# First full version of a fused cross-attention and routed/shared-expert FFN kernel in raw Bass with hand-placed semaphores

A Trainium2 kernel in raw Bass, reviewed for correctness before it was run.

## The reference

~~~python
import numpy as np
import jax
import jax.numpy as jnp
def _softmax(x, axis=-1):
    return jax.nn.softmax(x, axis=axis)
def _gelu(x):
    return jax.nn.gelu(x, approximate=True)
def _silu(x):
    return jax.nn.silu(x)
def _sigmoid(x):
    return jax.nn.sigmoid(x)
def _layernorm(x, axis=-1, eps=1e-05):
    m = jnp.mean(x, axis=axis, keepdims=True)
    v = jnp.var(x, axis=axis, keepdims=True)
    return (x - m) / jnp.sqrt(v + eps)
def _scatter_add(tgt, idx, src, axis=0):
    return tgt.at[idx].add(src)
def _segment_sum(src, seg, n):
    return jax.ops.segment_sum(src, seg, n)
kernel_name = 'mk_xattn_ffn_d1_seqx_r4_9e4585'
def setup_inputs(seed: int=0):
    np.random.seed(seed)
    _w = jnp.asarray
    def _rec_inputs():
        import jax
        import jax.numpy as jnp
        _rk = jax.random.key(seed)
        x = 7.22e-05 + 1 * jax.random.normal(jax.random.fold_in(_rk, 1), (4, 512, 512), jnp.float32)
        _lenS = 512 - jax.random.randint(jax.random.fold_in(_rk, 7), (4,), 0, max(1, 512 // 4) + 1, jnp.int32)
        _lenS2 = 512 - jax.random.randint(jax.random.fold_in(_rk, 8), (4,), 0, max(1, 512 // 4) + 1, jnp.int32)
        _ctx_1024P = jax.random.normal(jax.random.fold_in(_rk, 11), (4, 16, 256), jnp.float32)
        _ctx_1024c = jax.random.dirichlet(jax.random.fold_in(_rk, 511), 0.3 * jnp.ones((16,), jnp.float32), (4, 512))
        _ctx_1024t = jnp.einsum('bsk,bkd->bsd', _ctx_1024c, _ctx_1024P)
        _ctx_1024t = _ctx_1024t * jax.lax.rsqrt(jnp.mean(jnp.square(_ctx_1024t)) + 1e-12) * 0.953939
        ctx_1024 = 2.81802e-05 + 1.00001 * (_ctx_1024t + 0.3 * jax.random.normal(jax.random.fold_in(_rk, 611), (4, 512, 256), jnp.float32))
        return (x, ctx_1024)
    x, ctx_1024 = _rec_inputs()
    def _L0_xattn_setup():
        import jax, jax.numpy as jnp
        import numpy as np
        key = jax.random.key(seed)
        ks = jax.random.split(key, 6)
        B, L, N, C, D = (8, 128, 512, 256, 128)
        return {'teacher_logits': jax.random.normal(ks[0], (B, L, N), dtype=jnp.float32), 'teacher_features': jax.random.normal(ks[1], (B, N, C), dtype=jnp.float32), 'Wq': jax.random.normal(ks[2], (D, C), dtype=jnp.float32) * (1.0 / np.sqrt(C)), 'bq': jnp.zeros((D,), dtype=jnp.float32), 'Wk': jax.random.normal(ks[3], (D, C), dtype=jnp.float32) * (1.0 / np.sqrt(C)), 'bk': jnp.zeros((D,), dtype=jnp.float32)}
    _L0_xattn_all = _L0_xattn_setup()
    _L0_xattn_in = {k: v for k, v in _L0_xattn_all.items() if k in ('Wq', 'bq', 'Wk', 'bk')}
    del _L0_xattn_all
    def _L0_ffn_setup():
        import jax, jax.numpy as jnp
        import numpy as np
        NUM_EXPERTS = 8
        TOP_K = 2
        ROUTE_SCALE = 1.0
        DIM = 512
        HIDDEN = 256
        BATCH, SEQ = (4, 128)
        def _moe(x, gate, expert_bias, w1, w2, w3, shared_w1, shared_w2, shared_w3):
            bs, slen, dim = x.shape
            xt = x.reshape(-1, dim)
            scores = jax.nn.sigmoid((xt @ gate.T).astype(jnp.float32))
            _, sel = jax.lax.top_k(scores + expert_bias[None, :], TOP_K)
            top_scores = jnp.take_along_axis(scores, sel, axis=1) * ROUTE_SCALE
            flat_sel = sel.reshape(-1)
            order = jnp.argsort(flat_sel, stable=True)
            scores_sorted = top_scores.reshape(-1)[order]
            token_idx = order // TOP_K
            expert_ids = flat_sel[order]
            routed = xt[token_idx]
            routed = (routed.astype(jnp.float32) * scores_sorted[:, None]).astype(x.dtype)
            xb = routed.astype(jnp.bfloat16)
            out_r = jnp.zeros_like(routed)
            for e in range(NUM_EXPERTS):
                w1e = w1[e].astype(jnp.bfloat16)
                w2e = w2[e].astype(jnp.bfloat16)
                w3e = w3[e].astype(jnp.bfloat16)
                h = jax.nn.silu(xb @ w1e.T) * (xb @ w3e.T)
                oe = (h @ w2e.T).astype(routed.dtype)
                out_r = out_r + jnp.where((expert_ids == e)[:, None], oe, 0.0)
            hs = jax.nn.silu(xt @ shared_w1.T) * (xt @ shared_w3.T)
            out = hs @ shared_w2.T
            out = out.at[token_idx].add(out_r)
            return out.reshape(bs, slen, dim)
        key = jax.random.key(seed)
        ks = jax.random.split(key, 9)
        s = 0.02
        return {'x': jax.random.normal(ks[0], (BATCH, SEQ, DIM), jnp.float32), 'gate': jax.random.normal(ks[1], (NUM_EXPERTS, DIM), jnp.float32) * s, 'expert_bias': jnp.zeros((NUM_EXPERTS,), jnp.float32), 'w1': jax.random.normal(ks[2], (NUM_EXPERTS, HIDDEN, DIM), jnp.float32) * s, 'w2': jax.random.normal(ks[3], (NUM_EXPERTS, DIM, HIDDEN), jnp.float32) * s, 'w3': jax.random.normal(ks[4], (NUM_EXPERTS, HIDDEN, DIM), jnp.float32) * s, 'shared_w1': jax.random.normal(ks[5], (HIDDEN, DIM), jnp.float32) * s, 'shared_w2': jax.random.normal(ks[6], (DIM, HIDDEN), jnp.float32) * s, 'shared_w3': jax.random.normal(ks[7], (HIDDEN, DIM), jnp.float32) * s}
    _L0_ffn_all = _L0_ffn_setup()
    _L0_ffn_in = {k: v for k, v in _L0_ffn_all.items() if k in ('gate', 'expert_bias', 'w1', 'w2', 'w3', 'shared_w1', 'shared_w2', 'shared_w3')}
    del _L0_ffn_all
    return {'x': x, 'ctx_1024': ctx_1024, 'L0_xattn_Wq': _L0_xattn_in['Wq'], 'L0_xattn_bq': _L0_xattn_in['bq'], 'L0_xattn_Wk': _L0_xattn_in['Wk'], 'L0_xattn_bk': _L0_xattn_in['bk'], 'L0_ffn_gate': _L0_ffn_in['gate'], 'L0_ffn_expert_bias': _L0_ffn_in['expert_bias'], 'L0_ffn_w1': _L0_ffn_in['w1'], 'L0_ffn_w2': _L0_ffn_in['w2'], 'L0_ffn_w3': _L0_ffn_in['w3'], 'L0_ffn_shared_w1': _L0_ffn_in['shared_w1'], 'L0_ffn_shared_w2': _L0_ffn_in['shared_w2'], 'L0_ffn_shared_w3': _L0_ffn_in['shared_w3']}
def reference(x, ctx_1024, L0_xattn_Wq, L0_xattn_bq, L0_xattn_Wk, L0_xattn_bk, L0_ffn_gate, L0_ffn_expert_bias, L0_ffn_w1, L0_ffn_w2, L0_ffn_w3, L0_ffn_shared_w1, L0_ffn_shared_w2, L0_ffn_shared_w3):
    import jax
    import jax.numpy as jnp
    def _L0_xattn_ref(teacher_logits, teacher_features, Wq, bq, Wk, bk):
        import jax, jax.numpy as jnp
        import numpy as np
        query = jnp.einsum('bnc,dc->bnd', teacher_features, Wq) + bq
        key = jnp.einsum('bnc,dc->bnd', teacher_features, Wk) + bk
        energy = jnp.einsum('bnd,bmd->bnm', query, key)
        attention = jax.nn.softmax(energy, axis=-1)
        x_m = jnp.einsum('bln,bmn->blm', teacher_logits, attention)
        return x_m
    def _L0_ffn_ref(x, gate, expert_bias, w1, w2, w3, shared_w1, shared_w2, shared_w3):
        import jax, jax.numpy as jnp
        import numpy as np
        NUM_EXPERTS = 8
        TOP_K = 2
        ROUTE_SCALE = 1.0
        DIM = 512
        HIDDEN = 256
        BATCH, SEQ = (4, 128)
        def _moe(x, gate, expert_bias, w1, w2, w3, shared_w1, shared_w2, shared_w3):
            bs, slen, dim = x.shape
            xt = x.reshape(-1, dim)
            scores = jax.nn.sigmoid((xt @ gate.T).astype(jnp.float32))
            _, sel = jax.lax.top_k(scores + expert_bias[None, :], TOP_K)
            top_scores = jnp.take_along_axis(scores, sel, axis=1) * ROUTE_SCALE
            flat_sel = sel.reshape(-1)
            order = jnp.argsort(flat_sel, stable=True)
            scores_sorted = top_scores.reshape(-1)[order]
            token_idx = order // TOP_K
            expert_ids = flat_sel[order]
            routed = xt[token_idx]
            routed = (routed.astype(jnp.float32) * scores_sorted[:, None]).astype(x.dtype)
            xb = routed.astype(jnp.bfloat16)
            out_r = jnp.zeros_like(routed)
            for e in range(NUM_EXPERTS):
                w1e = w1[e].astype(jnp.bfloat16)
                w2e = w2[e].astype(jnp.bfloat16)
                w3e = w3[e].astype(jnp.bfloat16)
                h = jax.nn.silu(xb @ w1e.T) * (xb @ w3e.T)
                oe = (h @ w2e.T).astype(routed.dtype)
                out_r = out_r + jnp.where((expert_ids == e)[:, None], oe, 0.0)
            hs = jax.nn.silu(xt @ shared_w1.T) * (xt @ shared_w3.T)
            out = hs @ shared_w2.T
            out = out.at[token_idx].add(out_r)
            return out.reshape(bs, slen, dim)
        return _moe(x, gate, expert_bias, w1, w2, w3, shared_w1, shared_w2, shared_w3)
    x = x + _L0_xattn_ref(_layernorm(x, axis=-1), ctx_1024, L0_xattn_Wq, L0_xattn_bq, L0_xattn_Wk, L0_xattn_bk)
    x = x + _L0_ffn_ref(_layernorm(x, axis=-1), L0_ffn_gate, L0_ffn_expert_bias, L0_ffn_w1, L0_ffn_w2, L0_ffn_w3, L0_ffn_shared_w1, L0_ffn_shared_w2, L0_ffn_shared_w3)
    return x
_drawn_inputs = setup_inputs
def setup_inputs(seed=0):
    import zlib
    import numpy as np
    out = dict(_drawn_inputs(seed))
    spreads = {'L0_xattn_bq': (0.0, 0.1), 'L0_xattn_bk': (0.0, 2.0), 'L0_ffn_expert_bias': (0.0, 0.717)}
    factors = {'L0_ffn_gate': 5.204,
     'L0_ffn_w1': 4.066,
     'L0_ffn_w2': 4.052,
     'L0_ffn_w3': 4.052,
     'L0_ffn_shared_w1': 4.24,
     'L0_ffn_shared_w2': 4.122,
     'L0_ffn_shared_w3': 4.159}
    for name, (base, spread) in spreads.items():
        noise = np.random.default_rng([zlib.crc32(name.encode()), seed]).standard_normal(out[name].shape)
        drawn = base * np.exp(spread * noise) if base else spread * noise
        out[name] = jnp.asarray(drawn.astype(out[name].dtype))
    for name, factor in factors.items():
        out[name] = (out[name] * factor).astype(out[name].dtype)
    return out
~~~

## The kernel

A first version; none has passed the check yet.

The kernel computes LayerNorm-folded cross-attention for four batches in a software pipeline over all five engines. It then routes every token to two of eight experts by scattering scaled rows into 128-row slots in DRAM. A rolled loop over 39 slot tiles runs transpose, up, SiLU gate, down and store with two-deep rings. Half of the shared expert runs before that loop to cover the scatter, and half runs after it to cover the gathers that bring the routed rows back.

~~~python
from contextlib import ExitStack
import concourse.bass as bass
from concourse import mybir
F32 = mybir.dt.float32
BF16 = mybir.dt.bfloat16
I32 = mybir.dt.int32
U32 = mybir.dt.uint32
ALU = mybir.AluOpType
ACT = mybir.ActivationFunctionType
AX_X = mybir.AxisListType.X
P = 128
def build(nc, x, x_t, ctx_t, wq_t, wk_t, bq, bk, gate_t, bias, w13_t, w2_t, sw13_t, sw2_t, out):
    B, L, N = x.shape
    C = ctx_t.shape[1]
    D = wq_t.shape[1]
    E = w13_t.shape[0]
    HID = w2_t.shape[1]
    T = L // P
    G = B * T
    NC = N // P
    CC = C // P
    HC = HID // P
    TOPK = 2
    TILES = G * TOPK + E - 1
    EPS = 1e-5
    assert N == 512 and L == 512 and D == P and 2 * HID == 512
    x_rows = x.rearrange("b (t p) n -> b p t n", p=P)
    out_rows = out.rearrange("b (t p) n -> p (b t) n", p=P)
    xt_rows = x_t.rearrange("b (c p) l -> b p c l", p=P)
    ctx_rows = ctx_t.rearrange("b (c p) l -> b p c l", p=P)
    slots_x = nc.dram_tensor("slots_x", (TILES * P, N), BF16, kind="Internal").ap()
    slots_y = nc.dram_tensor("slots_y", (TILES * P, N), BF16, kind="Internal").ap()
    with ExitStack() as ctx:
        def sb(name, shape, dt=F32):
            return ctx.enter_context(nc.sbuf_tensor(name, shape, dt))
        def sem(name):
            return ctx.enter_context(nc.semaphore(name))
        x_sb = sb("x_sb", [P, G, N])
        ctx_sb = sb("ctx_sb", [P, CC, L])
        xt_sb = sb("xt_sb", [P, 2, NC, L])
        qk_sb = sb("qk_sb", [P, 2, L])
        p_sb = sb("p_sb", [P, 2, T, L])
        pt_sb = sb("pt_sb", [P, NC, L])
        xn_sb = sb("xn_sb", [P, T, N])
        xnt_sb = sb("xnt_sb", [P, NC, G * P])
        xs_sb = sb("xs_sb", [P, TOPK, G, N], BF16)
        w13_sb = sb("w13_sb", [P, E, NC, 2 * HID], BF16)
        w2_sb = sb("w2_sb", [P, E, HC, N], BF16)
        wqk_sb = sb("wqk_sb", [P, 2, CC, D])
        bqk_sb = sb("bqk_sb", [P, 2])
        gate_sb = sb("gate_sb", [P, NC, E])
        bias_sb = sb("bias_sb", [P, E])
        ident_f = sb("ident_f", [P, P])
        ident_b = sb("ident_b", [P, P], BF16)
        before_b = sb("before_b", [P, P], BF16)
        ones_b = sb("ones_b", [P, P], BF16)
        iota_e = sb("iota_e", [P, E])
        iota_t = sb("iota_t", [P, TILES])
        ones8 = sb("ones8", [P, E])
        negmax = sb("negmax", [P, G])
        rowsum = sb("rowsum", [P, G])
        rinv = sb("rinv", [P, G])
        stat6 = sb("stat6", [P, 2, T, 6])
        stat1 = sb("stat1", [P, G, 2])
        stat2 = sb("stat2", [P, G, 2])
        var1 = sb("var1", [P, G])
        var2 = sb("var2", [P, G])
        mhalf = sb("mhalf", [P, T])
        rstd1 = sb("rstd1", [P, G])
        shift1 = sb("shift1", [P, G])
        rstd2 = sb("rstd2", [P, G])
        shift2 = sb("shift2", [P, G])
        expz = sb("expz", [P, T, E])
        score = sb("score", [P, T, E])
        biased = sb("biased", [P, T, E])
        top8 = sb("top8", [P, T, 8])
        idx8 = sb("idx8", [P, T, 8], U32)
        idxf = sb("idxf", [P, T, 8])
        tmp_e = sb("tmp_e", [P, TOPK, T, E])
        onehot = sb("onehot", [P, TOPK, G, E])
        chosen = sb("chosen", [P, G + 1, E], BF16)
        topscore = sb("topscore", [P, TOPK, G])
        count_i = sb("count_i", [P, E], I32)
        tiles_i = sb("tiles_i", [P, E], I32)
        tiles_f = sb("tiles_f", [P, E])
        ends = sb("ends", [P, E])
        base = sb("base", [P, E])
        slot_i = sb("slot_i", [P, TOPK, G], I32)
        table_i = sb("table_i", [P, TILES], I32)
        sw13_sb = xt_sb[:, 0, :, :]
        sw2_sb = ctx_sb[:, :, :]
        sg_sb = p_sb[:, 0, 0:2, :]
        sh_sb = p_sb[:, 1, :, :].rearrange("p (r m) l -> p r m l", r=2)
        RING = 2
        xe_sb = xt_sb[:, 1, 0, :].bitcast(BF16).rearrange("p (r n) -> p r n", r=2)
        xet_sb = xt_sb[:, 1, 1, :].bitcast(BF16).rearrange("p (r n) -> p r n", r=2)
        ge_sb = xt_sb[:, 1, 2, :].rearrange("p (r n) -> p r n", r=2)
        he_sb = xt_sb[:, 1, 3, 0:256].bitcast(BF16).rearrange("p (r n) -> p r n", r=2)
        het_sb = xt_sb[:, 1, 3, 256:512].bitcast(BF16).rearrange("p (r n) -> p r n", r=2)
        ye_sb = qk_sb[:, 0, :].bitcast(BF16).rearrange("p (r n) -> p r n", r=2)
        zero_b = xn_sb[:, 0, 0:N // 2].bitcast(BF16)
        all_tmp = qk_sb[:, 1, 0:TOPK * G * E].rearrange("p (k g e) -> p k g e", k=TOPK, e=E)
        pos = qk_sb[:, 1, TOPK * G * E:(TOPK + 1) * G * E].rearrange("p (g e) -> p g e", e=E)
        table_f = qk_sb[:, 1, 384:384 + 2 * TILES].rearrange("p (r t) -> p r t", r=2)
        slot_f = qk_sb[:, 1, 480:480 + TOPK * G].rearrange("p (k g) -> p k g", k=TOPK)
        yg_sb = xs_sb
        bank = [ctx.enter_context(nc.psum_tensor(f"bank{i}", [P, 512], F32)) for i in range(8)]
        S = bank[0:3]
        TR = bank[3:5]
        O = bank[5:7]
        GB = bank[7]
        SU = [bank[0:2], bank[3:5]]
        SY = bank[5:7]
        XE = bank[0:2]
        HE = bank[2:4]
        HT = [bank[4], bank[7]]
        YE = bank[5:7]
        wqk_in, small_in, zero_out, sw_in = (sem(n) for n in ("wqk_in", "small_in", "zero_out", "sw_in"))
        ctx_in = sem("ctx_in")
        xt_in = [sem(f"xt_in{i}") for i in range(2)]
        x_in = [sem(f"x_in{i}") for i in range(B)]
        w_in = sem("w_in")
        const_made, ident_made, zero_made = sem("const_made"), sem("ident_made"), sem("zero_made")
        proj_done, qk_ready, e_done = sem("proj_done"), sem("qk_ready"), sem("e_done")
        max_ready, exp_done, rinv_ready, pn_ready = (sem(n) for n in ("max_ready", "exp_done", "rinv_ready", "pn_ready"))
        tr_done = [sem(f"tr_done{i}") for i in range(2)]
        tr_out = [sem(f"tr_out{i}") for i in range(2)]
        pv_done, ln1_ready, xshift_ready, x1_ready, ln2_ready, xn_ready = (
            sem(n) for n in ("pv_done", "ln1_ready", "xshift_ready", "x1_ready", "ln2_ready", "xn_ready"))
        gate_done, expz_ready, top_ready = sem("gate_done"), sem("expz_ready"), sem("top_ready")
        xs_ready = [sem(f"xs_ready{k}") for k in range(TOPK)]
        dve_step = sem("dve_step")
        var1_ready, rstd1_ready, var2_ready, rstd2_ready = (
            sem(n) for n in ("var1_ready", "rstd1_ready", "var2_ready", "rstd2_ready"))
        rank_done, slots_ready, scattered = sem("rank_done"), sem("slots_ready"), sem("scattered")
        su_done, sg_ready, sh_ready, sd_done, sy_added = (
            sem(n) for n in ("su_done", "sg_ready", "sh_ready", "sd_done", "sy_added"))
        xe_in = [sem(f"xe_in{i}") for i in range(RING)]
        ye_out = [sem(f"ye_out{i}") for i in range(RING)]
        xtr_done, xet_ready, up_done, ge_ready, he_ready, htr_done, het_ready, down_done, ye_ready = (
            sem(n) for n in ("xtr_done", "xet_ready", "up_done", "ge_ready", "he_ready", "htr_done",
                             "het_ready", "down_done", "ye_ready"))
        gathered = [sem(f"gathered{g}") for g in range(G)]
        y_added, final_ready, stored = sem("y_added"), sem("final_ready"), sem("stored")
        def group_p(b):
            return 0 if b == 0 else 2 * b - 1
        def group_x(b):
            return min(2 * b + 2, 2 * B - 1)
        def used(group, t):
            return group * (T // 2) + t // 2 + 1
        block = ctx.enter_context(nc.Block())
        @block.sync
        def _(sp):
            sp.dma_start(wqk_sb[:, 0, :, :], wq_t.rearrange("(c p) d -> p c d", p=P)).then_inc(wqk_in, 16)
            sp.dma_start(wqk_sb[:, 1, :, :], wk_t.rearrange("(c p) d -> p c d", p=P)).then_inc(wqk_in, 16)
            sp.dma_start(bqk_sb[:, 0:1], bq).then_inc(wqk_in, 16)
            sp.dma_start(bqk_sb[:, 1:2], bk).then_inc(wqk_in, 16)
            def load_batch(b):
                if b >= 1:
                    sp.wait_ge(proj_done, 2 * b)
                sp.dma_start(ctx_sb[:, :, :], ctx_rows[b]).then_inc(ctx_in, 16)
                sp.dma_start(x_sb[:, b * T:(b + 1) * T, :], x_rows[b]).then_inc(x_in[b], 16)
                if b >= 2:
                    sp.wait_ge(pv_done, T * (b - 2) + T)
                sp.dma_start(xt_sb[:, b % 2, :, :], xt_rows[b]).then_inc(xt_in[b % 2], 16)
            load_batch(0)
            sp.dma_start(gate_sb[:, :, :], gate_t.rearrange("(c p) e -> p c e", p=P)).then_inc(small_in, 16)
            sp.dma_start(bias_sb[:, :], bias).then_inc(small_in, 16)
            load_batch(1)
            sp.wait_ge(zero_made, 1)
            sp.dma_start(slots_x.rearrange("(t p) n -> p t n", p=P),
                         zero_b.unsqueeze(1).broadcast_to([P, TILES, N])).then_inc(zero_out, 16)
            load_batch(2)
            load_batch(3)
            sp.wait_ge(proj_done, 2 * B)
            sp.dma_start(sw2_sb, sw2_t.rearrange("(c p) n -> p c n", p=P)).then_inc(sw_in, 16)
            sp.wait_ge(pv_done, T * (B - 1))
            sp.dma_start(sw13_sb, sw13_t.rearrange("(c p) n -> p c n", p=P)).then_inc(sw_in, 16)
            def load_tile(i, r):
                sp.dma_start(xe_sb[:, r, :], slots_x[bass.ds(i * P, P), :]).then_inc(xe_in[r], 16)
            def store_tile(i, r):
                sp.wait_ge(ye_ready, i + 1)
                sp.dma_start(slots_y[bass.ds(i * P, P), :], ye_sb[:, r, :]).then_inc(ye_out[r], 16)
            sp.wait_ge(pv_done, T * B)
            sp.wait_ge(scattered, 16 * TOPK * G)
            load_tile(0, 0)
            load_tile(1, 1)
            with sp.Fori(0, TILES - 3, 2) as i:
                for r in range(2):
                    sp.wait_ge(xtr_done, i + (r + 1))
                    load_tile(i + (r + 2), r)
                    store_tile(i + r, r)
            i = TILES - 3
            sp.wait_ge(xtr_done, i + 1)
            load_tile(i + 2, 0)
            for r in range(3):
                store_tile(i + r, r % 2)
            for g in range(G):
                sp.wait_ge(final_ready, g + 1)
                sp.dma_start(out_rows[:, g, :], x_sb[:, g, :]).then_inc(stored, 16)
            sp.wait_ge(stored, 16 * G)
        @block.gpsimd
        def _(pool):
            nc.gpsimd.memset(xn_sb[:, 0, 0:N // 2], 0.0).then_inc(zero_made, 1)
            nc.gpsimd.memset(ident_f[:, :], 0.0).then_inc(const_made, 1)
            nc.gpsimd.memset(ident_b[:, :], 0.0).then_inc(const_made, 1)
            nc.gpsimd.memset(ones_b[:, :], 1.0).then_inc(const_made, 1)
            nc.gpsimd.memset(ones8[:, :], 1.0).then_inc(const_made, 1)
            nc.gpsimd.memset(mhalf[:, :], -0.5).then_inc(const_made, 1)
            nc.gpsimd.memset(chosen[:, :, :], 0.0).then_inc(const_made, 1)
            nc.gpsimd.iota(iota_e[:, :], [[1, E]], base=0, channel_multiplier=0,
                           allow_small_or_imprecise_dtypes=True).then_inc(const_made, 1)
            nc.gpsimd.iota(iota_t[:, :], [[1, TILES]], base=0, channel_multiplier=0,
                           allow_small_or_imprecise_dtypes=True).then_inc(const_made, 1)
            pool.wait_ge(const_made, 8)
            nc.gpsimd.affine_select(out=ident_f[:, :], in_=ident_f[:, :], compare_op=ALU.not_equal, fill=1.0,
                                    base=0, pattern=[[-1, P]], channel_multiplier=1).then_inc(ident_made, 1)
            nc.gpsimd.affine_select(out=ident_b[:, :], in_=ident_b[:, :], compare_op=ALU.not_equal, fill=1.0,
                                    base=0, pattern=[[-1, P]], channel_multiplier=1).then_inc(ident_made, 1)
            nc.gpsimd.affine_select(out=before_b[:, :], in_=ones_b[:, :], compare_op=ALU.is_gt, fill=0.0,
                                    base=0, pattern=[[1, P]], channel_multiplier=-1).then_inc(ident_made, 1)
            def load_experts(lo, hi):
                for e in range(lo, hi):
                    pool.dma_start(w13_sb[:, e, :, :], w13_t[e].rearrange("(c p) n -> p c n", p=P)).then_inc(w_in, 16)
                    pool.dma_start(w2_sb[:, e, :, :], w2_t[e].rearrange("(c p) n -> p c n", p=P)).then_inc(w_in, 16)
            def rstd(b, var, var_ready, out_, out_ready):
                g = slice(b * T, (b + 1) * T)
                pool.wait_ge(var_ready, b + 1)
                nc.gpsimd.tensor_tensor(out_[:, g], var[:, g], mhalf[:, :], ALU.pow).then_inc(out_ready, 1)
            def shift_x(b):
                pool.wait_ge(ln1_ready, b + 1)
                for t in range(T):
                    g = b * T + t
                    nc.gpsimd.tensor_scalar(x_sb[:, g, :], x_sb[:, g, :], shift1[:, g:g + 1], 1.0,
                                            ALU.add, ALU.mult).then_inc(xshift_ready, 1)
            def normalise(b):
                pool.wait_ge(rinv_ready, b + 1)
                for t in range(T):
                    g = b * T + t
                    nc.gpsimd.tensor_scalar(p_sb[:, b % 2, t, :], p_sb[:, b % 2, t, :], rinv[:, g:g + 1], 1.0,
                                            ALU.mult, ALU.mult).then_inc(pn_ready, 1)
            def scale_rows(b):
                pool.wait_ge(top_ready, b + 1)
                for t in range(T):
                    g = b * T + t
                    nc.gpsimd.tensor_scalar(xs_sb[:, 0, g, :], xn_sb[:, t, :], topscore[:, 0, g:g + 1], 1.0,
                                            ALU.mult, ALU.mult).then_inc(xs_ready[0], 1)
            rstd(0, var1, var1_ready, rstd1, rstd1_ready)
            normalise(0)
            shift_x(0)
            for j in range(B):
                load_experts(2 * j, 2 * j + 2)
                if j + 1 < B:
                    rstd(j + 1, var1, var1_ready, rstd1, rstd1_ready)
                    normalise(j + 1)
                    shift_x(j + 1)
                if j >= 1:
                    scale_rows(j - 1)
                rstd(j, var2, var2_ready, rstd2, rstd2_ready)
            scale_rows(B - 1)
            pool.wait_ge(slots_ready, 1)
            pool.wait_ge(zero_out, 16)
            pool.wait_ge(xs_ready[0], G)
            pool.wait_ge(xs_ready[1], G)
            for g in range(G):
                for k in range(TOPK):
                    pool.indirect_dma_start(
                        out=slots_x, out_offset=bass.IndirectOffsetOnAxis(ap=slot_i[:, k, g:g + 1], axis=0),
                        in_=xs_sb[:, k, g, :], in_offset=None).then_inc(scattered, 16)
            pool.wait_ge(scattered, 16 * TOPK * G)
            pool.wait_ge(ye_out[0], 16 * ((TILES + 1) // 2))
            pool.wait_ge(ye_out[1], 16 * (TILES // 2))
            for g in range(G):
                for k in range(TOPK):
                    pool.indirect_dma_start(
                        out=yg_sb[:, k, g, :], out_offset=None,
                        in_=slots_y, in_offset=bass.IndirectOffsetOnAxis(ap=slot_i[:, k, g:g + 1], axis=0),
                    ).then_inc(gathered[g], 16)
        @block.scalar
        def _(act):
            def project_out(b):
                for i in range(2):
                    act.wait_ge(proj_done, 2 * b + i + 1)
                    if b >= 1:
                        act.wait_ge(e_done, T * b)
                    nc.scalar.activation(qk_sb[:, i, :], S[i][:, :], ACT.Identity,
                                         bias=bqk_sb[:, i:i + 1]).then_inc(qk_ready, 1)
            def exps(b):
                for t in range(T):
                    g = b * T + t
                    act.wait_ge(max_ready, g + 1)
                    if b >= 2 and t == 0:
                        for i in range(2):
                            act.wait_ge(tr_done[i], used(group_p(b - 2), T - 1))
                    nc.scalar.activation(p_sb[:, b % 2, t, :], S[(2 + t) % 3][:, :], ACT.Exp,
                                         bias=negmax[:, g:g + 1],
                                         accum_out=rowsum[:, g:g + 1]).then_inc(exp_done, 1)
            def p_out(b):
                if b >= 1:
                    act.wait_ge(pv_done, T * b)
                for t in range(0, T, 2):
                    act.wait_ge(tr_done[0], used(group_p(b), t))
                    nc.scalar.activation(pt_sb[:, :, t * P:(t + 1) * P],
                                         TR[0][:, :].rearrange("p (c m) -> p c m", c=NC), ACT.Copy).then_inc(tr_out[0], 1)
            def x_out(b):
                for t in range(0, T, 2):
                    g = b * T + t
                    act.wait_ge(tr_done[0], used(group_x(b), t))
                    nc.scalar.activation(xnt_sb[:, :, g * P:(g + 1) * P],
                                         TR[0][:, :].rearrange("p (c m) -> p c m", c=NC), ACT.Copy).then_inc(tr_out[0], 1)
            def gate_exp(b):
                act.wait_ge(gate_done, b + 1)
                if b >= 1:
                    act.wait_ge(top_ready, b)
                nc.scalar.activation(expz[:, :, :], GB[:, 0:T * E].rearrange("p (t e) -> p t e", e=E), ACT.Exp,
                                     scale=-1.0).then_inc(expz_ready, 1)
            def ln2(b):
                for t in range(T):
                    g = b * T + t
                    act.wait_ge(ln2_ready, b + 1)
                    if g == 0:
                        act.wait_ge(zero_out, 16)
                    if b >= 1 and t == 0:
                        for i in range(2):
                            act.wait_ge(tr_done[i], used(group_x(b - 1), T - 1))
                        act.wait_ge(xs_ready[0], T * b)
                        act.wait_ge(xs_ready[1], T * b)
                    nc.scalar.activation(xn_sb[:, t, :], x_sb[:, g, :], ACT.Identity,
                                         bias=shift2[:, g:g + 1], scale=rstd2[:, g:g + 1]).then_inc(xn_ready, 1)
            act.wait_ge(wqk_in, 64)
            project_out(0)
            exps(0)
            for j in range(B + 1):
                if j + 1 < B:
                    project_out(j + 1)
                    exps(j + 1)
                if j < B:
                    p_out(j)
                if j >= 1:
                    x_out(j - 1)
                    gate_exp(j - 1)
                if j < B:
                    ln2(j)
            def shared_silu(b):
                for m in range(HC):
                    n = HC * b + m
                    act.wait_ge(su_done, n + 1)
                    if n >= 2:
                        act.wait_ge(sh_ready, n - 1)
                    nc.scalar.activation(sg_sb[:, n % 2, :], SU[n % 2][0][:, :], ACT.Silu).then_inc(sg_ready, 1)
            for b in range(B // 2):
                shared_silu(b)
            def silu(i, r):
                act.wait_ge(up_done, i + 1)
                nc.scalar.activation(ge_sb[:, r, :], HE[r][:, 0:HID], ACT.Silu).then_inc(ge_ready, 1)
            def het_out(i, r):
                act.wait_ge(htr_done, i + 1)
                nc.scalar.activation(het_sb[:, r, :], HT[r][:, 0:HID // 2].bitcast(BF16), ACT.Copy).then_inc(het_ready, 1)
            def ye_copy(i, r, first=False):
                act.wait_ge(down_done, i + 1)
                if not first:
                    act.wait_ge(ye_out[r], (i + (2 - r)) // 2 * 16 if isinstance(i, int) else i * 8)
                nc.scalar.activation(ye_sb[:, r, :], YE[r][:, :], ACT.Copy).then_inc(ye_ready, 1)
            silu(0, 0)
            for i in range(2):
                silu(i + 1, (i + 1) % 2)
                het_out(i, i % 2)
                ye_copy(i, i % 2, first=True)
            with act.Fori(2, TILES - 1, 2) as i:
                for r in range(2):
                    silu(i + (r + 1), (r + 1) % 2)
                    het_out(i + r, r)
                    act.wait_ge(down_done, i + (r + 1))
                    act.wait_ge(ye_out[r], i * 8)
                    nc.scalar.activation(ye_sb[:, r, :], YE[r][:, :], ACT.Copy).then_inc(ye_ready, 1)
            i = TILES - 1
            het_out(i, 0)
            ye_copy(i, 0)
            for b in range(B // 2, B):
                shared_silu(b)
        @block.vector
        def _(dve):
            steps = [0]
            def step(ins):
                steps[0] += 1
                ins.then_inc(dve_step, 1)
                dve.wait_ge(dve_step, steps[0])
            def ln1(b):
                dve.wait_ge(x_in[b], 16)
                for t in range(T):
                    ins = nc.vector.bn_stats(stat6[:, 0, t, :], x_sb[:, b * T + t, :])
                step(ins)
                for t in range(T):
                    ins = nc.vector.bn_aggr(stat1[:, b * T + t, :], stat6[:, 0, t, :])
                step(ins)
                g = slice(b * T, (b + 1) * T)
                nc.vector.tensor_scalar(var1[:, g], stat1[:, g, 1], EPS, None, ALU.add).then_inc(var1_ready, 1)
                dve.wait_ge(rstd1_ready, b + 1)
                nc.vector.scalar_tensor_tensor(shift1[:, g], stat1[:, g, 0], -1.0, rstd1[:, g], ALU.mult,
                                               ALU.mult).then_inc(ln1_ready, 1)
            def maxes(b):
                for t in range(T):
                    g = b * T + t
                    dve.wait_ge(e_done, g + 1)
                    nc.vector.reduce_max(negmax[:, g:g + 1], S[(2 + t) % 3][:, :], AX_X, negate=True).then_inc(max_ready, 1)
            def sums(b):
                dve.wait_ge(exp_done, T * (b + 1))
                g = slice(b * T, (b + 1) * T)
                nc.vector.reciprocal(rinv[:, g], rowsum[:, g]).then_inc(rinv_ready, 1)
            def p_out(b):
                if b >= 1:
                    dve.wait_ge(pv_done, T * b)
                for t in range(1, T, 2):
                    dve.wait_ge(tr_done[1], used(group_p(b), t))
                    nc.vector.tensor_copy(pt_sb[:, :, t * P:(t + 1) * P],
                                          TR[1][:, :].rearrange("p (c m) -> p c m", c=NC)).then_inc(tr_out[1], 1)
            def x_out(b):
                for t in range(1, T, 2):
                    g = b * T + t
                    dve.wait_ge(tr_done[1], used(group_x(b), t))
                    nc.vector.tensor_copy(xnt_sb[:, :, g * P:(g + 1) * P],
                                          TR[1][:, :].rearrange("p (c m) -> p c m", c=NC)).then_inc(tr_out[1], 1)
            def top2(b):
                g = slice(b * T, (b + 1) * T)
                dve.wait_ge(expz_ready, b + 1)
                if b == 0:
                    dve.wait_ge(small_in, 32)
                    dve.wait_ge(const_made, 8)
                step(nc.vector.tensor_scalar(expz[:, :, :], expz[:, :, :], 1.0, None, ALU.add))
                step(nc.vector.reciprocal(score[:, :, :], expz[:, :, :]))
                step(nc.vector.tensor_tensor(biased[:, :, :], score[:, :, :],
                                             bias_sb[:, :].unsqueeze(1).broadcast_to([P, T, E]), ALU.add))
                for t in range(T):
                    ins = nc.vector.max(top8[:, t, :], biased[:, t, :])
                step(ins)
                for t in range(T):
                    ins = nc.vector.max_index(idx8[:, t, :], top8[:, t, :], biased[:, t, :])
                step(ins)
                step(nc.vector.tensor_copy(idxf[:, :, :], idx8[:, :, :]))
                for k in range(TOPK):
                    ins = nc.vector.tensor_tensor(onehot[:, k, g, :], iota_e[:, :].unsqueeze(1).broadcast_to([P, T, E]),
                                                  idxf[:, :, k:k + 1].broadcast_to([P, T, E]), ALU.is_equal)
                step(ins)
                nc.vector.tensor_tensor(chosen[:, g, :], onehot[:, 0, g, :], onehot[:, 1, g, :], ALU.add)
                step(nc.vector.tensor_tensor(tmp_e[:, :, :, :], onehot[:, :, g, :],
                                             score[:, :, :].unsqueeze(1).broadcast_to([P, TOPK, T, E]), ALU.mult))
                nc.vector.tensor_reduce(topscore[:, :, g], tmp_e[:, :, :, :], AX_X, ALU.add).then_inc(top_ready, 1)
            def scale_rows(b):
                dve.wait_ge(top_ready, b + 1)
                for t in range(T):
                    g = b * T + t
                    nc.vector.tensor_scalar(xs_sb[:, 1, g, :], xn_sb[:, t, :], topscore[:, 1, g:g + 1], None,
                                            ALU.mult).then_inc(xs_ready[1], 1)
            def x1(b):
                for t in range(T):
                    g = b * T + t
                    dve.wait_ge(xshift_ready, g + 1)
                    dve.wait_ge(pv_done, g + 1)
                    nc.vector.scalar_tensor_tensor(x_sb[:, g, :], O[t % 2][:, :], rstd1[:, g:g + 1], x_sb[:, g, :],
                                                   ALU.mult, ALU.add).then_inc(x1_ready, 1)
                    dve.wait_ge(x1_ready, g + 1)
                    step(nc.vector.bn_stats(stat6[:, 1, t, :], x_sb[:, g, :]))
                    step(nc.vector.bn_aggr(stat2[:, g, :], stat6[:, 1, t, :]))
                g = slice(b * T, (b + 1) * T)
                nc.vector.tensor_scalar(var2[:, g], stat2[:, g, 1], EPS, None, ALU.add).then_inc(var2_ready, 1)
                dve.wait_ge(rstd2_ready, b + 1)
                nc.vector.scalar_tensor_tensor(shift2[:, g], stat2[:, g, 0], -1.0, rstd2[:, g],
                                               ALU.mult, ALU.mult).then_inc(ln2_ready, 1)
            ln1(0)
            maxes(0)
            sums(0)
            for j in range(B + 1):
                if j + 1 < B:
                    ln1(j + 1)
                    maxes(j + 1)
                if j < B:
                    p_out(j)
                if j + 1 < B:
                    sums(j + 1)
                if j >= 1:
                    x_out(j - 1)
                    top2(j - 1)
                    scale_rows(j - 1)
                if j < B:
                    x1(j)
            dve.wait_ge(rank_done, 1)
            step(nc.vector.tensor_scalar(count_i[:, :], GB[:, G * E:(G + 1) * E], float(P - 1), None, ALU.add))
            step(nc.vector.tensor_scalar(tiles_i[:, :], count_i[:, :], P.bit_length() - 1, None,
                                         ALU.logical_shift_right))
            step(nc.vector.tensor_copy(tiles_f[:, :], tiles_i[:, :]))
            step(nc.vector.tensor_tensor_scan(ends[:, :], ones8[:, :], tiles_f[:, :], 0.0, ALU.mult, ALU.add))
            step(nc.vector.tensor_tensor(base[:, :], ends[:, :], tiles_f[:, :], ALU.subtract))
            step(nc.vector.scalar_tensor_tensor(
                pos, base[:, :].unsqueeze(1).broadcast_to([P, G, E]), float(P),
                GB[:, 0:G * E].rearrange("p (g e) -> p g e", e=E), ALU.mult, ALU.add))
            step(nc.vector.tensor_tensor(all_tmp, onehot[:, :, :, :],
                                         pos.unsqueeze(1).broadcast_to([P, TOPK, G, E]), ALU.mult))
            step(nc.vector.tensor_reduce(slot_f[:, :, :], all_tmp, AX_X, ALU.add))
            nc.vector.tensor_copy(slot_i[:, :, :], slot_f[:, :, :]).then_inc(slots_ready, 1)
            step(nc.vector.tensor_scalar(table_f[:, 0, :], iota_t[:, :], ends[:, 0:1], None, ALU.is_ge))
            for e in range(1, E - 1):
                step(nc.vector.scalar_tensor_tensor(table_f[:, e % 2, :], iota_t[:, :], ends[:, e:e + 1],
                                                    table_f[:, (e + 1) % 2, :], ALU.is_ge, ALU.add))
            nc.vector.tensor_copy(table_i[:, :], table_f[:, (E - 2) % 2, :]).then_inc(slots_ready, 1)
            def shared_gate(b):
                for m in range(HC):
                    n = HC * b + m
                    dve.wait_ge(sg_ready, n + 1)
                    if b >= 2 and m == 0:
                        dve.wait_ge(sd_done, T * (b - 1))
                    nc.vector.tensor_tensor(sh_sb[:, b % 2, m, :], sg_sb[:, n % 2, :], SU[n % 2][1][:, :],
                                            ALU.mult).then_inc(sh_ready, 1)
            def shared_add(b):
                for t in range(T):
                    g = b * T + t
                    dve.wait_ge(sd_done, g + 1)
                    nc.vector.tensor_tensor(x_sb[:, g, :], x_sb[:, g, :], SY[t % 2][:, :], ALU.add).then_inc(sy_added, 1)
            for b in range(B // 2):
                shared_gate(b)
                if b >= 1:
                    shared_add(b - 1)
            shared_add(B // 2 - 1)
            def xet_out(i, r):
                dve.wait_ge(xtr_done, i + 1)
                nc.vector.tensor_copy(xet_sb[:, r, :], XE[r][:, 0:N // 2].bitcast(BF16)).then_inc(xet_ready, 1)
            def gated(i, r):
                dve.wait_ge(ge_ready, i + 1)
                nc.vector.tensor_tensor(he_sb[:, r, :], ge_sb[:, r, :], HE[r][:, HID:2 * HID],
                                        ALU.mult).then_inc(he_ready, 1)
            xet_out(0, 0)
            xet_out(1, 1)
            gated(0, 0)
            with dve.Fori(0, TILES - 3, 2) as i:
                for r in range(2):
                    xet_out(i + (r + 2), r)
                    gated(i + (r + 1), (r + 1) % 2)
            xet_out(TILES - 1, 0)
            gated(TILES - 2, 1)
            gated(TILES - 1, 0)
            for b in range(B // 2, B):
                shared_gate(b)
                if b > B // 2:
                    shared_add(b - 1)
            shared_add(B - 1)
            for g in range(G):
                dve.wait_ge(gathered[g], 32)
                dve.wait_ge(sy_added, g + 1)
                nc.vector.tensor_tensor(x_sb[:, g, :], x_sb[:, g, :], yg_sb[:, 0, g, :], ALU.add).then_inc(y_added, 1)
                dve.wait_ge(y_added, g + 1)
                nc.vector.tensor_tensor(x_sb[:, g, :], x_sb[:, g, :], yg_sb[:, 1, g, :], ALU.add).then_inc(final_ready, 1)
        @block.tensor
        def _(pe):
            def project(b):
                pe.wait_ge(ctx_in, 16 * (b + 1))
                for i in range(2):
                    if b >= 1:
                        pe.wait_ge(exp_done, T * (b - 1) + 2 + i)
                    for c in range(CC):
                        mm = nc.tensor.matmul(S[i][:, :], wqk_sb[:, i, c, :], ctx_sb[:, c, :],
                                              start=(c == 0), stop=(c == CC - 1))
                    mm.then_inc(proj_done, 1)
            def energies(b):
                pe.wait_ge(qk_ready, 2 * b + 2)
                for t in range(T):
                    g = b * T + t
                    if g >= 3 and t == 0:
                        pe.wait_ge(exp_done, T * b)
                    if t == 3:
                        pe.wait_ge(exp_done, g - 2)
                    nc.tensor.matmul(S[(2 + t) % 3][:, :], qk_sb[:, 0, t * P:(t + 1) * P], qk_sb[:, 1, :],
                                     start=True, stop=True).then_inc(e_done, 1)
            def transposes(group, t, src):
                n = used(group, t)
                if n >= 2:
                    pe.wait_ge(tr_out[t % 2], n - 1)
                for c in range(NC):
                    mm = nc.tensor.transpose(TR[t % 2][:, c * P:(c + 1) * P], src[:, c * P:(c + 1) * P], ident_f[:, :])
                mm.then_inc(tr_done[t % 2], 1)
            def p_transpose(b):
                for t in range(T):
                    pe.wait_ge(pn_ready, b * T + t + 1)
                    transposes(group_p(b), t, p_sb[:, b % 2, t, :])
            def x_transpose(b):
                for t in range(T):
                    pe.wait_ge(xn_ready, b * T + t + 1)
                    transposes(group_x(b), t, xn_sb[:, t, :])
            def gate(b):
                if b == 0:
                    pe.wait_ge(small_in, 32)
                for i in range(2):
                    pe.wait_ge(tr_out[i], used(group_x(b), T - 1))
                if b >= 1:
                    pe.wait_ge(expz_ready, b)
                for t in range(T):
                    g = b * T + t
                    for c in range(NC):
                        mm = nc.tensor.matmul(GB[:, t * E:(t + 1) * E], xnt_sb[:, c, g * P:(g + 1) * P],
                                              gate_sb[:, c, :], start=(c == 0), stop=(c == NC - 1))
                mm.then_inc(gate_done, 1)
            def attend(b):
                pe.wait_ge(xt_in[b % 2], 16 * (b // 2 + 1))
                for i in range(2):
                    pe.wait_ge(tr_out[i], used(group_p(b), T - 1))
                for t in range(T):
                    g = b * T + t
                    if g >= 2:
                        pe.wait_ge(x1_ready, g - 1)
                    for c in range(NC):
                        mm = nc.tensor.matmul(O[t % 2][:, :], xt_sb[:, b % 2, c, t * P:(t + 1) * P], pt_sb[:, c, :],
                                              start=(c == 0), stop=(c == NC - 1))
                    mm.then_inc(pv_done, 1)
            pe.wait_ge(wqk_in, 64)
            pe.wait_ge(ident_made, 3)
            project(0)
            energies(0)
            for j in range(B + 1):
                if j + 1 < B:
                    project(j + 1)
                    energies(j + 1)
                if j < B:
                    p_transpose(j)
                if j >= 1:
                    x_transpose(j - 1)
                    gate(j - 1)
                if j < B:
                    attend(j)
            def ranks():
                pe.wait_ge(top_ready, B)
                ranks_ps = GB[:, 0:(G + 1) * E].rearrange("p (g e) -> p g e", e=E)
                nc.tensor.matmul(ranks_ps, before_b[:, :], chosen[:, :, :], start=True, stop=False)
                for g in range(G):
                    mm = nc.tensor.matmul(ranks_ps[:, g + 1:G + 1, :], ones_b[:, :],
                                          chosen[:, g:g + 1, :].broadcast_to([P, G - g, E]),
                                          start=False, stop=(g == G - 1))
                mm.then_inc(rank_done, 1)
            def shared_up(b):
                for m in range(HC):
                    n = HC * b + m
                    if n >= 2:
                        pe.wait_ge(sh_ready, n - 1)
                    for i in range(2):
                        for c in range(NC):
                            mm = nc.tensor.matmul(
                                SU[n % 2][i][:, :], sw13_sb[:, c, i * HID + m * P:i * HID + (m + 1) * P],
                                xnt_sb[:, c, b * L:(b + 1) * L], start=(c == 0), stop=(c == NC - 1))
                    mm.then_inc(su_done, 1)
            def shared_down(b):
                pe.wait_ge(sh_ready, HC * (b + 1))
                for t in range(T):
                    g = b * T + t
                    if g >= 2:
                        pe.wait_ge(sy_added, g - 1)
                    for m in range(HC):
                        mm = nc.tensor.matmul(SY[t % 2][:, :], sh_sb[:, b % 2, m, t * P:(t + 1) * P], sw2_sb[:, m, :],
                                              start=(m == 0), stop=(m == HC - 1))
                    mm.then_inc(sd_done, 1)
            ranks()
            pe.wait_ge(sw_in, 32)
            for b in range(B // 2):
                shared_up(b)
                if b >= 1:
                    shared_down(b - 1)
            shared_down(B // 2 - 1)
            def x_tile(i, r):
                pe.wait_ge(xe_in[r], i)
                for c in range(NC):
                    mm = nc.tensor.transpose(XE[r][:, c * P // 2:(c + 1) * P // 2].bitcast(BF16),
                                             xe_sb[:, r, c * P:(c + 1) * P], ident_b[:, :])
                mm.then_inc(xtr_done, 1)
            def up(i, r):
                pe.wait_ge(xet_ready, i + 1)
                e = pe.value_load(table_i[0:1, bass.ds(i, 1)], min_val=0, max_val=E - 1)
                for c in range(NC):
                    mm = nc.tensor.matmul(HE[r][:, :], xet_sb[:, r, c * P:(c + 1) * P],
                                          w13_sb[:, bass.ds(e, 1), c, :], start=(c == 0), stop=(c == NC - 1))
                mm.then_inc(up_done, 1)
            def down(i, r):
                pe.wait_ge(he_ready, i + 1)
                for m in range(HC):
                    mm = nc.tensor.transpose(HT[r][:, m * P // 2:(m + 1) * P // 2].bitcast(BF16),
                                             he_sb[:, r, m * P:(m + 1) * P], ident_b[:, :])
                mm.then_inc(htr_done, 1)
                e = pe.value_load(table_i[0:1, bass.ds(i, 1)], min_val=0, max_val=E - 1)
                pe.wait_ge(het_ready, i + 1)
                for m in range(HC):
                    mm = nc.tensor.matmul(YE[r][:, :], het_sb[:, r, m * P:(m + 1) * P],
                                          w2_sb[:, bass.ds(e, 1), m, :], start=(m == 0), stop=(m == HC - 1))
                mm.then_inc(down_done, 1)
            pe.wait_ge(w_in, 32 * E)
            pe.wait_ge(slots_ready, 2)
            x_tile(16, 0)
            up(0, 0)
            x_tile(16, 1)
            def tile_step(i, r, more, ahead, first=False):
                if more:
                    if not first:
                        pe.wait_ge(he_ready, i)
                    up(i + 1, (r + 1) % 2)
                if ahead:
                    pe.wait_ge(xet_ready, i + 1)
                    x_tile((i - r) * 8 + 32, r)
                if not first:
                    pe.wait_ge(ye_ready, i - 1)
                down(i, r)
            tile_step(0, 0, True, True, first=True)
            tile_step(1, 1, True, True, first=True)
            with pe.Fori(2, TILES - 3, 2) as i:
                tile_step(i, 0, True, True)
                tile_step(i + 1, 1, True, True)
            tile_step(TILES - 3, 0, True, True)
            tile_step(TILES - 2, 1, True, False)
            tile_step(TILES - 1, 0, False, False)
            for b in range(B // 2, B):
                if b == B // 2:
                    pe.wait_ge(ye_ready, TILES)
                shared_up(b)
                if b > B // 2:
                    shared_down(b - 1)
            shared_down(B - 1)
_OUTS = [((4, 512, 512), "float32")]
def kernel(x, ctx_1024, L0_xattn_Wq, L0_xattn_bq, L0_xattn_Wk, L0_xattn_bk, L0_ffn_gate, L0_ffn_expert_bias,
           L0_ffn_w1, L0_ffn_w2, L0_ffn_w3, L0_ffn_shared_w1, L0_ffn_shared_w2, L0_ffn_shared_w3):
    import numpy as np
    import concourse.bacc as bacc
    from concourse.bass_utils import run_bass_kernel_spmd as run
    def turned(a):
        return np.swapaxes(np.asarray(a), -1, -2)
    arrays = {
        "x": x,
        "x_t": turned(x),
        "ctx_t": turned(ctx_1024),
        "wq_t": turned(L0_xattn_Wq),
        "wk_t": turned(L0_xattn_Wk),
        "bq": np.asarray(L0_xattn_bq).reshape(-1, 1),
        "bk": np.asarray(L0_xattn_bk).reshape(-1, 1),
        "gate_t": turned(L0_ffn_gate),
        "bias": np.broadcast_to(np.asarray(L0_ffn_expert_bias), (P, L0_ffn_expert_bias.shape[0])),
        "w13_t": turned(np.concatenate([np.asarray(L0_ffn_w1), np.asarray(L0_ffn_w3)], axis=1)),
        "w2_t": turned(L0_ffn_w2),
        "sw13_t": turned(np.concatenate([np.asarray(L0_ffn_shared_w1), np.asarray(L0_ffn_shared_w3)], axis=0)),
        "sw2_t": turned(L0_ffn_shared_w2),
    }
    arrays = {f"{n}_dram": np.ascontiguousarray(a) for n, a in arrays.items()}
    nc = bacc.Bacc("TRN2", target_bir_lowering=False, num_devices=1)
    args = [nc.dram_tensor(n, a.shape, mybir.dt.from_np(a.dtype), kind="ExternalInput").ap() for n, a in arrays.items()]
    shape, dtype = _OUTS[0]
    args.append(nc.dram_tensor("out_dram", shape, mybir.dt.from_np(np.dtype(dtype)), kind="ExternalOutput").ap())
    build(nc, *args)
    r = run(nc, [arrays], core_ids=[0])
    return r.results[0]["out_dram"]
~~~

## The check

The check is the build for the chip, then a run in the instruction-level simulator with its race detector on. The run must end, and the outputs must be finite and agree with the reference within bounds. The ways it can end:

A. it passes
B. a data race: two accesses to the same memory (SBUF, PSUM or DRAM) that nothing orders, a PSUM bank conflict among them
C. a semaphore race: a wait that different increments can meet, or an increment or clear that is not ordered with a wait and can change what the wait sees
D. deadlock or hang: instructions wait on each other for ever, whether the build finds the cycle, the simulator stops, or the run times out
E. NaN or inf turns up in an output or on the way
F. wrong values: finite, but they differ from the reference by more than the check allows
G. a read of memory that was never written or still holds another tile's data, or an access out of bounds
H. the build refuses the kernel: no space, an operand or instruction that the hardware rules do not allow, or a check of the builder such as low-precision accumulation
I. the chip stops the program with an error

## The review, before the run

Constants: T=4, G=16, NC=4, HC=2, E=8, TILES = 16·2+7 = 39.

**Ring `ye_sb` / `ye_out` (least trust).** ScalarE writes a slot, SP stores it, and `ye_out[r]` gains 16 per store.
- Before tile n is copied into slot r, the stores that can have happened there are tiles r, r+2, …, n−2. That is (n−r)/2 stores.
- In the ScalarE loop, `act.wait_ge(ye_out[r], i * 8)` with even i asks for 16·i/2, which is correct. `Fori(2, TILES - 1, 2)` covers tiles 2 to 37.
- The last tile goes through `ye_copy(i, 0)` with the Python int i=38. There `(i + (2 - r)) // 2 * 16` gives 40//2·16 = 320.
- Slot 0 has had only tiles 0, 2, …, 36 stored, which is 19 stores or 304. The twentieth is tile 38 itself.
- SP's `store_tile(38, 0)` waits `ye_ready >= 39`, and only the blocked copy would supply that increment. No other instruction increments `ye_out[0]`.
- ScalarE waits for SP and SP waits for ScalarE. PE then stops at `pe.wait_ge(ye_ready, TILES)` and Pool at `ye_out[0] >= 320`. The right value is `(i - r) // 2 * 16` = 304.

The remaining question is whether anything fails earlier.

**Attention banks.** `S[0]` and `S[1]` are rewritten after `exp_done >= T(b-1)+2+i`. `S[2]` is rewritten after `exp_done >= T*b`, and at t=3 after `g-2`. The row max precedes the exp through `max_ready`. Safe.

**TR banks.** The group order p0, p1, x0, p2, x1, p3, x2, x3 matches `group_p` and `group_x`. Each group adds two per bank and the final `tr_out` is 16. Safe.

**O and GB.** O is guarded by `x1_ready >= g-1`. GB is guarded by `expz_ready` and `top_ready`, and the rank matmul waits `top_ready >= 4`. Accumulation groups in GB run one after another, so a later `start` clears only the bits of finished groups, as the Trainium skill's "PSUM — Partial Sum Buffer" page describes.

**SBUF reuse.** `ctx_sb` becomes `sw2_sb` after `proj_done >= 8`. `xt_sb[:,0]` becomes `sw13_sb` after `pv_done >= 12`. `xt_sb[:,1]` becomes the rings after `pv_done >= 16`. `zero_b` is held until `zero_out`. `xn_sb` waits for the transposes and both `xs_ready`. All ordered.

**Expert loop, other rings.**
- The PE order up(i+1), x_tile(i+2), down(i) protects `xet_sb`, `he_sb` and `het_sb`. `he_ready >= i` protects HE and `ge_sb`, and `ye_ready >= i-1` protects YE.
- The `xe_in` targets 16, 32, (i−r)·8+32 are right, and every loop and tail covers tiles 0 to 38. Nothing blocks before the last copy.
- Bank hand-over from the shared expert is covered by `sh_ready >= 4`. YE is covered because `gated` follows `shared_add` on VectorE.

**Semaphore sharing.** Multi-DMA semaphores are waited on at their full totals: 64, 32, 256 and 512. `ctx_in`, `xt_in` and `xe_in` issue their next load only after the previous wait was met. Safe.

**Scatter.** The 32 indirect writes have unique slots, follow `zero_out`, and precede the loads through `scattered`. A detector that treats each as a write of all of `slots_x` could object; a small risk.

**Build.** The buffers add up to about 212,450 bytes per partition. The skill's "SBUF — State Buffer" page leaves about 208 KiB (212,992), so they fit narrowly. The fp32-to-bf16 weight loads are issued from GpSimd, where casting is allowed. The `bass.ds(e,1)` operand keeps a size-one dimension, which should match on free size.

**Uninitialised reads and numerics.** `chosen[:, G]` is zeroed, `slots_x` is zeroed and all of `slots_y` is stored. Rank, base and table arithmetic is exact in fp32. The folded LayerNorm is valid because attention rows sum to 1.

A 1%, B 5%, C 1%, D 84%, E 1%, F 1%, G 1%, H 5%, I 1%.

Forecast: D.

## The result

The version deadlocked.

~~~text
DeadlockException: Deadlock detected!
simulate(): machine quiescent with 6 timeline(s) still parked — deadlock:
  core 0 I-1193: parked on SemWait { wait: SyncWait { sync_type: semaphore, id: 146, ant_name: Some("sg_ready"), wait_mode: sem_ge_imm, wait_value: Some(5), wait_reg: None }, receive_overhead_ns: 11 }
  core 0 I-137: parked on SemWait { wait: SyncWait { sync_type: semaphore, id: 162, ant_name: Some("ye_ready"), wait_mode: sem_ge_imm, wait_value: Some(39), wait_reg: None }, receive_overhead_ns: 0 }
  core 0 I-2326: parked on SemWait { wait: SyncWait { sync_type: semaphore, id: 162, ant_name: Some("ye_ready"), wait_mode: sem_ge_imm, wait_value: Some(39), wait_reg: None }, receive_overhead_ns: 12 }
  core 0 I-384: parked on SemWait { wait: SyncWait { sync_type: semaphore, id: 152, ant_name: Some("ye_out0"), wait_mode: sem_ge_imm, wait_value: Some(320), wait_reg: None }, receive_overhead_ns: 8 }
  core 0 I-690: parked on SemWait { wait: SyncWait { sync_type: semaphore, id: 152, ant_name: Some("ye_out0"), wait_mode: sem_ge_imm, wait_value: Some(320), wait_reg: None }, receive_overhead_ns: 8 }
  core 0 I-692: parked on DeviceAcquire { device: Engine { engine: Activation, component: WAIT_STAGE }, role: OTHER, parts: DeviceParts { mask: 65535, mode: 0 } }
  Core 0: SP waits for ACT, ACT waits for SP.
  The program has branches, so an instruction said to be still to come may never run.
  Core 0: SP is stuck at I-137 (DMACopy, kernel.py:183): ye_ready (Sem162) is 38 and must be >= 39. ACT I-690 (Activation, kernel.py:363) would add 1, but ACT is stuck at it.
  Core 0: ACT is stuck at I-690 (Activation, kernel.py:363): ye_out0 (Sem152) is 304 and must be >= 320. SP I-137 (DMACopy, kernel.py:183) would add 16, but SP is stuck at it.
  Core 0: PL is stuck at I-384 (EventSemaphore, just before kernel.py:275): ye_out0 (Sem152) is 304 and must be >= 320. SP I-137 (DMACopy, kernel.py:183) would add 16, but SP is stuck at it.
  Core 0: DVE is stuck at I-1193 (EventSemaphore, just before kernel.py:511): sg_ready (Sem146) is 4 and must be >= 5. ACT I-693 (Activation, kernel.py:350) would add 1, but comes 2 instructions after I-690, where ACT is stuck; 3 more instructions would add to it.
  Core 0: PE is stuck at I-2326 (EventSemaphore, just before kernel.py:643): ye_ready (Sem162) is 38 and must be >= 39. ACT I-690 (Activation, kernel.py:363) would add 1, but ACT is stuck at it.
~~~

## The repair

A later version passed the same check. Against the failing version:

~~~diff
--- before.py
+++ after.py
@@ -359,7 +359,7 @@
             def ye_copy(i, r, first=False):
                 act.wait_ge(down_done, i + 1)
                 if not first:
-                    act.wait_ge(ye_out[r], (i + (2 - r)) // 2 * 16 if isinstance(i, int) else i * 8)
+                    act.wait_ge(ye_out[r], 16 * (i // 2))
                 nc.scalar.activation(ye_sb[:, r, :], YE[r][:, :], ACT.Copy).then_inc(ye_ready, 1)
             silu(0, 0)
             for i in range(2):
~~~

## Why

**The fault.** The wait is in ScalarE's `ye_copy`:

`act.wait_ge(ye_out[r], (i + (2 - r)) // 2 * 16 if isinstance(i, int) else i * 8)`

It should hold the copy of tile i into slot r of `ye_sb` until the earlier stores from that slot have landed. For a Python int, the formula also counts the store of tile i itself, for either parity of i. That store can only be issued after the copy.

**Where it applies.** `TILES` is 16·2+8−1 = 39.
- Tiles 0 and 1 go through `ye_copy` with `first=True`, which skips this wait.
- Tiles 2 to 37 are copied in `act.Fori(2, TILES - 1, 2)`. That is 18 trips of two tiles, with a separate wait `act.wait_ge(ye_out[r], i * 8)`, which is correct.
- The only call that reaches the faulty line is the tail `ye_copy(i, 0)` with i = 38. It asks for (38+2)//2·16 = 320.

**What SP can supply.** `sp.Fori(0, TILES - 3, 2)` makes 18 trips and stores tiles 0 to 35, which is 18 stores from slot 0. The tail then stores tiles 36, 37 and 38. Before tile 38, slot 0 has had 19 stores, so `ye_out0` is 19·16 = 304, the value the tool prints.

**The cycle, in code order.**
- ScalarE's wait for `ye_out0 >= 320` stands before the tile 38 copy, and that copy would raise `ye_ready` from 38 to 39. The 38 is 2 copies before the loop plus 36 inside it.
- SP's `sp.wait_ge(ye_ready, i + 1)`, here 39, stands before the tile 38 store, and that store would raise `ye_out0` from 304 to 320.

Each wait therefore needs what stands behind the other. The tool says the same: "SP waits for ACT, ACT waits for SP."

**The other parked engines are consequences.**
- PE is at `pe.wait_ge(ye_ready, TILES)`, before the second half of the shared expert.
- Pool waits for `ye_out0 >= 320` before the gathers. For Pool that number is right, since it needs all 20 stores.
- VectorE waits for `sg_ready >= 5`. The first half gave 2 batches × 2 = 4, and the fifth comes from ScalarE's `shared_silu`, after the blocked copy.

**The repair.** The single changed line is `act.wait_ge(ye_out[r], 16 * (i // 2))`. For i = 38 it asks for 304, which the store of tile 36 completes. For odd i it counts (i−1)/2 stores, so it is right for slot 1 as well.

This is a cure and does not merely silence the check. The wait still orders the copy after the last store that reads the slot, and it no longer demands a store that has yet to be issued. Dropping the `isinstance` branch changes nothing in this program, because no call of `ye_copy` receives a `Fori` loop variable. The diff has no other hunk, and the later version passed, so nothing after the copy needed mending.

**Not settled.** The report does not say which source line I-692 comes from. The tool shows it parked for the Activation engine's wait stage.

## On a chip

It would hang on the chip too: the two semaphore waits need each other's increments, whatever the timing. This rests on the kernel's code, and the Trainium skill's "Debugging Trainium Hangs" page lists an unsatisfiable set of semaphore waits as a cause of kernel-level hangs.

## The review in hindsight

The review was right, both on the letter and on the cause. The deciding step was to list the stores that can precede a copy, "tiles r, r+2, …, n−2", and to put the one real argument into the int branch: "40//2·16 = 320" stood against "19 stores or 304". It then checked that no other instruction increments `ye_out[0]` and that SP's store of tile 38 waits for the blocked copy.

It also predicted where PE and Pool stop, and its value 304 equals the repaired wait for i = 38. Its finding that nothing blocks earlier agrees with `ye_ready` standing at 38. It did not mention VectorE's stop at `sg_ready`, which is only a consequence.

## What to carry to other kernels

When a ring's steady loop is written once and its tail is written separately, put the last tile's real index into the tail's wait. Count only the releases that can come before that use of the slot; a target that cannot be reached without the same item's own release, when that release comes after the use being guarded, can never be met. As a quick test, put the tail index into the loop's formula too: here 38·8 = 304 against 320 shows the disagreement without a run.
